# A change to a kernel

A Trainium2 kernel in raw Bass. Each change is traced through the code before it is run; then its result is given, and at the end why.

## The inputs

From the reference program:

~~~python
kernel_name = 'mk_macaron_d2_jaxref_r4_8089a6'
~~~

The reference program's inputs, by name, type and shape:

~~~text
L0_attn_x: float32 [4, 1024, 256]
L0_attn_wq: float32 [256, 256]
L0_attn_wk: float32 [256, 256]
L0_attn_wv: float32 [256, 256]
L0_attn_wgq: float32 [256, 128]
L0_attn_wgk: float32 [256, 128]
L0_attn_wgv: float32 [256, 128]
L0_attn_r_out_w: float32 [128, 256]
L0_attn_gate_local_w: float32 [16, 16]
L0_attn_gate_remote_w: float32 [16, 16]
L0_attn_w_out: float32 [256, 256]
L0_ffn_w1: float32 [1024, 256]
L0_ffn_b1: float32 [1024]
L0_ffn_w2: float32 [256, 1024]
L0_ffn_b2: float32 [256]
L1_attn_w_qkv: float32 [768, 256]
L1_attn_w_proj: float32 [256, 256]
L1_attn_b_proj: float32 [256]
L1_attn_rpe_q_table: float32 [16, 16, 63]
L1_attn_rpe_k_table: float32 [16, 16, 63]
L1_attn_rpe_v_table: float32 [16, 63, 16]
L1_ffn_weight: float32 [256, 256]
L1_ffn_ln_gamma: float32 [256]
L1_ffn_ln_beta: float32 [256]
~~~

## The kernel

This version passes the check below. Parts that the changes do not touch are left out, as marked.

~~~python
import numpy as np
import concourse.bass as bass
from concourse import mybir
from contextlib import ExitStack
F32 = mybir.dt.float32
F16 = mybir.dt.float16
ALU = mybir.AluOpType
ACT = mybir.ActivationFunctionType
AX = mybir.AxisListType
P = 128
B, S, D = 4, 1024, 256
NT = B * S // P
TPB = S // P
KD = D // P
HID = 1024
MH = HID // P
CT = 4
NC = NT // CT
CW = CT * P
ONE = 16
class Count:
    def __init__(self, sem, base=0, it=None, per=0):
        self.sem, self.k, self.it, self.per = sem, base, it, per
    def value(self):
        return ONE + self.k if self.it is None else ONE + self.it * self.per + self.k
def step(eng, ins, c):
    ins.then_inc(c.sem, 1)
    c.k += 1
    eng.wait_ge(c.sem, c.value())
def arm(sp, s):
    for x in s.values():
        sp.sem_inc(x, ONE)
def sems(nc, ctx, prefix, names):
    s = {n: nc.alloc_semaphore(f"{prefix}_{n}") for n in names.split()}
    def clear():
        with nc.Block() as block:
            @block.sync
            def _(sp):
                for x in s.values():
                    sp.sem_clear(x)
        for x in s.values():
            nc.release_semaphore(x)
    ctx.callback(clear)
    return s
STW = 1 + 4 * 6 + 4 * 2
def token_stats(nc, dve, rows, st, mv_out, n, c):
    sums = st[:, 1:25].rearrange("p (t s) -> p t s", t=4)
    agg = st[:, 25:33].rearrange("p (t s) -> p t s", t=4)
    for t in range(n):
        last = nc.vector.bn_stats(sums[:, t, :], rows[:, t, :])
    step(dve, last, c)
    nc.vector.memset(st[:, 0:1], 0.0)
    for t in range(n):
        last = nc.vector.bn_aggr(agg[:, t, :], sums[:, t, :])
    step(dve, last, c)
    step(dve, nc.vector.tensor_scalar(mv_out, agg[:, 0:n, :], 1.0, None, ALU.mult), c)
def prep_phase(nc, G, A):
    with ExitStack() as ctx:
        sb = lambda n, s, d=F32: ctx.enter_context(nc.sbuf_tensor(n, s, d))
# ... lines 60 to 68 left out
        pt = ctx.enter_context(nc.psum_tensor("pt0", [P, 4, 512], F32))
        pa = ctx.enter_context(nc.psum_tensor("pa0", [P, 512], F32))
# ... lines 71 to 73 left out
        def _(sp):
            arm(sp, s)
            sp.dma_start(G.x[:, :, :], A["x"].rearrange("b (t p) d -> p (b t) d", p=P)).then_inc(s["x_in"], 16)
            sp.dma_start(w1n[:, :, :], A["w1"].rearrange("(m p) d -> p m d", p=P)).then_inc(s["w1_in"], 16)
            sp.dma_start(w2n[:, :, :], A["w2"].rearrange("(k p) h -> p k h", p=P)).then_inc(s["w2_in"], 16)
            sp.dma_start(G.b1[:, :], A["b1"].rearrange("(m p) -> p m", p=P),
                         allow_slow_non_contiguous=True).then_inc(s["b_in"], 16)
            sp.dma_start(G.b2h[:, :], A["b2"].partition_broadcast(P)).then_inc(s["b_in"], 16)
            sp.wait_ge(s["b_in"], ONE + 32)
        @block.gpsimd
        def _(pool):
            nc.gpsimd.memset(G.ident[:, :], 0.0).then_inc(s["zero"], 1)
            nc.gpsimd.memset(G.ones[:, :], 1.0).then_inc(s["ones"], 1)
            pool.wait_ge(s["zero"], ONE + 1)
            nc.gpsimd.affine_select(out=G.ident[:, :], in_=G.ident[:, :], compare_op=ALU.not_equal, fill=1.0,
                                    base=0, pattern=[[-1, P]], channel_multiplier=1).then_inc(s["ident"], 1)
# ... lines 90 to 92 left out
            def do(ins):
                step(dve, ins, c)
            def sign(w, out, n):
                flat = pos[:, 0:n]
                do(nc.vector.tensor_scalar(flat, w, 0.0, None, ALU.is_lt))
                do(nc.vector.scalar_tensor_tensor(out, w, 0.0, flat, ALU.is_gt, ALU.subtract))
# ... lines 99 to 147 left out
def ffn_phase(nc, G, r):
    with ExitStack() as ctx:
        sb = lambda n, s, d=F32: ctx.enter_context(nc.sbuf_tensor(f"f{r}_{n}", s, d))
        ps = lambda n, s: ctx.enter_context(nc.psum_tensor(f"f{r}_{n}", s, F32))
# ... lines 152 to 167 left out
        OUT_PER = 7
        @block.sync
        def _(sp):
            arm(sp, s)
        @block.scalar
        def _(act):
            act.wait_ge(s["eps"], ONE + 1)
            nc.scalar.activation(sd[:, :], G.mv[:, :, 1], ACT.Sqrt, bias=eps[:, :]).then_inc(s["sd"], 1)
            with act.Fori(0, NC) as i:
                for k in range(KD):
                    act.wait_ge(s["xT"], ONE + i * KD + k + 1)
                    if k == 0:
                        act.wait_ge(s["H"], ONE + i * MH)
                    nc.scalar.activation(xhi[:, k, :], psT[:, k, :], ACT.Copy).then_inc(s["xhi"], 1)
                for m in range(MH):
                    act.wait_ge(s["H"], ONE + i * MH + m + 1)
# ... lines 184 to 188 left out
                    if m >= 2:
                        act.wait_ge(s["Y"], ONE + i * MH + m - 1)
                    nc.scalar.activation(hhi[:, m % 2, :], h[:, m % 2, :], ACT.Copy).then_inc(s["hhi"], 1)
        @block.vector
        def _(dve):
# ... lines 194 to 223 left out
            def hidden(i, m):
                if m < 2:
                    pe.wait_ge(s["h"], ONE + i * MH)
                else:
                    pe.wait_ge(s["h"], ONE + i * MH + m - 1)
                for k in range(KD):
                    for part, x in enumerate((xhi, xlo)):
                        last = nc.tensor.matmul(psH[:, m % 2, :], G.sw1T[:, k, m * P:m * P + P], x[:, k, :],
                                                start=(k + part == 0), stop=(k == KD - 1 and part == 1))
                last.then_inc(s["H"], 1)
            def down(i, m):
                pe.wait_ge(s["hlo"], ONE + i * MH + m + 1)
                for t in range(CT):
                    for part, x in enumerate((hhi, hlo)):
                        last = nc.tensor.matmul(psY[:, t, 0:D], x[:, m % 2, t * P:t * P + P], G.sw2T[:, m, :],
                                                start=(m + part == 0), stop=(m == MH - 1 and part == 1))
                last.then_inc(s["Y"], 1)
# ... lines 241 to 255 left out
NEG = -1e30
WIN = 64
NH, HD = 16, 16
HQ = NH // 4
LH, NL = 8, 64
CHUNK = S // NL
LW = 192
def rstd_phase(nc, G, name, eps_value):
    with ExitStack() as ctx:
        sd = ctx.enter_context(nc.sbuf_tensor(f"{name}_sd", [P, NT], F32))
        eps = ctx.enter_context(nc.sbuf_tensor(f"{name}_eps", [P, 1], F32))
# ... lines 267 to 269 left out
        def _(sp):
            arm(sp, s)
        @block.scalar
        def _(act):
            act.wait_ge(s["eps"], ONE + 1)
            nc.scalar.activation(sd[:, :], G.mv[:, :, 1], ACT.Sqrt, bias=eps[:, :]).then_inc(s["sd"], 1)
        @block.vector
        def _(dve):
            step(dve, nc.vector.memset(eps[:, :], eps_value), Count(s["eps"]))
            dve.wait_ge(s["sd"], ONE + 1)
            step(dve, nc.vector.reciprocal(G.rstd[:, :], sd[:, :]), Count(s["rstd"]))
def local_phase(nc, G, A):
    rstd_phase(nc, G, "a0n", 1e-5)
    with ExitStack() as ctx:
        sb = lambda n, s, d=F32: ctx.enter_context(nc.sbuf_tensor(f"a0_{n}", s, d))
        ps = lambda n, s: ctx.enter_context(nc.psum_tensor(f"a0_{n}", s, F32))
# ... lines 286 to 299 left out
        QT = sb("QT", [P, HQ, S])
        KT = sb("KT", [P, HQ, P + S])
        V = sb("V", [P, TPB, D])
        GQT = sb("GQT", [P, 2, S])
        GKT = sb("GKT", [P, 2, NL])
        GV = sb("GV", [P, LH // 2, 32])
# ... lines 306 to 312 left out
        PT = sb("PT", [P, 2, 1024])
# ... lines 314 to 323 left out
        R = ps("R", [P, 4, 512])
        Z = ps("Z", [P, 4, 512])
# ... lines 326 to 328 left out
        PROJ = ([("q", m, c) for c in range(2) for m in range(HQ)] + [("k", m, c) for c in range(2) for m in range(HQ)]
                + [("gq", m, c) for m in range(2) for c in range(2)] + [("v", t, 0) for t in range(0, TPB, 2)]
                + [("g", 0, 0), ("gate", 0, 0)])
        NPJ = len(PROJ)
        UNITS = [(t, hq) for t in range(TPB) for hq in range(HQ)]
        NU = len(UNITS)
        def pj_done(i, j):
            return i * ((NPJ + 1) // 2) + (j + 2) // 2, i * (NPJ // 2) + (j + 1) // 2
# ... lines 337 to 353 left out
        NWIN = 16 * (8 + 4 + 2 * NH)
# ... lines 355 to 393 left out
        def _(act):
            copy = lambda o_, i_: nc.scalar.activation(o_, i_, ACT.Copy)
            with act.Fori(0, B) as i:
# ... lines 397 to 403 left out
                for u in range(NU + 1):
# ... lines 405 to 414 left out
                    if u >= 1:
                        v = u - 1
                        act.wait_ge(s["T"], ONE + 2 * (i * NU + v) + 1)
                        if v >= 2:
                            act.wait_ge(s["O"], ONE + i * NU + v - 1)
                        copy(PT[:, v % 2, 0:512], Z[:, 0, :]).then_inc(s["PTa"], 1)
                for g in range(2):
                    if g == 0:
# ... lines 423 to 439 left out
        def _(dve):
            copy = lambda o_, i_: nc.vector.tensor_copy(o_, i_)
            def do(ins, name, value):
                ins.then_inc(s[name], 1)
                dve.wait_ge(s[name], ONE + value)
            dve.wait_ge(s["masks"], ONE + 1)
            with dve.Fori(0, B) as i:
# ... lines 447 to 461 left out
                for u in range(NU + 2):
# ... lines 463 to 473 left out
                    if 1 <= u <= NU:
                        v = u - 1
                        dve.wait_ge(s["T"], ONE + 2 * (i * NU + v) + 2)
                        if v >= 2:
                            dve.wait_ge(s["O"], ONE + i * NU + v - 1)
                        copy(PT[:, v % 2, 512:1024], Z[:, 1, :]).then_inc(s["PTd"], 1)
                    if u >= 2:
                        v = u - 2
# ... lines 482 to 536 left out
        def _(pe):
            pe.wait_ge(s["w_in"], ONE + NWIN)
            pe.wait_ge(s["masks"], ONE + 1)
            mm = nc.tensor.matmul
            with pe.Fori(0, B) as i:
                pe.wait_ge(s["xn"], ONE + i * TPB + TPB)
# ... lines 543 to 551 left out
                for j, (kind, m, c) in enumerate(PROJ):
# ... lines 553 to 556 left out
                    for k in range(KD):
                        fl = dict(start=k == 0, stop=k == KD - 1)
                        cols = slice(c * 512, c * 512 + 512)
                        if kind in ("q", "k", "gq"):
                            w = {"q": wq, "k": wk, "gq": wgq}[kind]
                            ins = mm(bank, w[:, k, 4 * m:4 * m + 4, :].rearrange("p h d -> p (h d)"), xT[:, k, cols], **fl)
                    if kind == "v":
                        for t in (m, m + 1):
                            for k in range(KD):
                                ins = mm(bank[:, (t - m) * D:(t - m) * D + D], xT[:, k, t * P:t * P + P], wv[:, k, :],
                                         start=k == 0, stop=k == KD - 1)
                    if kind == "g":
                        pe.wait_ge(s["pooled"], ONE + i * 3 + 3)
                        for mg in range(2):
                            for k in range(KD):
                                ins = mm(bank[:, mg * NL:mg * NL + NL],
                                         wgk[:, k, 4 * mg:4 * mg + 4, :].rearrange("p h d -> p (h d)"), xp[:, k, 0, :],
                                         start=k == 0, stop=k == KD - 1)
                        for k in range(KD):
                            ins = mm(bank[:, P:2 * P], xp[:, k, :, :].rearrange("p a n -> p (a n)"), wgv[:, k, :],
                                     start=k == 0, stop=k == KD - 1)
                    if kind == "gate":
                        for t in range(TPB):
                            for mq in range(HQ):
                                ins = mm(bank[:, t * 32:t * 32 + 32], QT[:, mq, t * P:t * P + P],
                                         gates[:, mq, :, :].rearrange("p a h -> p (a h)"),
                                         start=mq == 0, stop=mq == HQ - 1)
# ... lines 584 to 587 left out
                for u in range(NU + 2):
                    if u < NU:
# ... lines 590 to 592 left out
                        for c in range(4):
                            rows = slice(32 * c, 32 * c + HD)
                            ins = mm(R[:, c, 0:LW],
                                     QT[rows, hq, t * P:t * P + P], KT[rows, hq, t * P + WIN:t * P + WIN + LW],
                                     start=True, stop=True)
# ... lines 598 to 609 left out
                    if u >= 2:
# ... lines 611 to 616 left out
                        for c in range(4):
                            cols = slice((4 * hq + c) * HD, (4 * hq + c) * HD + HD)
                            if t > 0:
                                mm(Z[:, 2, c * HD:c * HD + HD], PT[:, v % 2, c * 256:c * 256 + P], V[:, t - 1, cols],
                                   start=True, stop=False)
                            ins = mm(Z[:, 2, c * HD:c * HD + HD], PT[:, v % 2, c * 256 + P:c * 256 + 256], V[:, t, cols],
                                     start=t == 0, stop=True)
                        ins.then_inc(s["O"], 1)
                pe.wait_ge(s["norm"], ONE + i * NU + NU)
                for g in range(2):
# ... lines 627 to 629 left out
                    for t in tiles:
# ... lines 631 to 633 left out
                        for h in range(LH):
                            rows = slice(32 * (h % 4), 32 * (h % 4) + HD)
                            at = (2 * q + h // 4) * NL
                            ins = mm(R[:, h % 4, at:at + NL], GQT[rows, h // 4, t * P:t * P + P],
                                     GKT[rows, h // 4, :], start=True, stop=True)
                        ins.then_inc(s["lS"], 1)
# ... lines 640 to 647 left out
                    for t in tiles:
# ... lines 649 to 651 left out
                        for a in range(LH // 2):
                            ins = mm(R[:, q, a * 32:a * 32 + 32], slT[:, q, a * P:a * P + P], GV[:, a, :],
                                     start=True, stop=True)
                        ins.then_inc(s["C"], 1)
# ... lines 656 to 659 left out
                    for t in tiles:
                        q, n = t % 4, i * TPB + t + 1
                        pe.wait_ge(s["Dev"], ONE + n)
                        mm(R[:, q, 0:D], remT[:, q, :], wr[:, :], start=True, stop=True).then_inc(s["E"], 1)
                    for t in tiles:
                        q, n = t % 4, i * TPB + t + 1
# ... lines 666 to 669 left out
                    for t in tiles:
                        q, n = t % 4, i * TPB + t + 1
                        pe.wait_ge(s["Fev"], ONE + n)
                        for k in range(KD):
                            ins = mm(R[:, q, 0:D], oT[:, q, k * P:k * P + P], wo[:, k, :],
                                     start=k == 0, stop=k == KD - 1)
                        ins.then_inc(s["out"], 1)
def bit_phase(nc, G, A, r, out=None):
    rstd_phase(nc, G, f"b{r}n", 1e-5)
    QB, CLIP = 128.0, float(np.float32(128.0 - 1e-5))
    with ExitStack() as ctx:
        sb = lambda n, sh, d=F32: ctx.enter_context(nc.sbuf_tensor(f"b{r}_{n}", sh, d))
        ps = lambda n, sh: ctx.enter_context(nc.psum_tensor(f"b{r}_{n}", sh, F32))
# ... lines 683 to 708 left out
        OUT_PER = 5
        @block.sync
        def _(sp):
            arm(sp, s)
            sp.dma_start(w[:, :, :], A["weight"].rearrange("(k p) d -> p k d", p=P)).then_inc(s["w_in"], 16)
            sp.dma_start(gm[:, :], A["gamma"].partition_broadcast(P)).then_inc(s["gb_in"], 16)
            sp.dma_start(bt[:, :], A["beta"].partition_broadcast(P)).then_inc(s["gb_in"], 16)
            sp.wait_ge(s["gb_in"], ONE + 32)
        @block.gpsimd
        def _(pool):
            pool.wait_ge(s["wsum"], ONE + 1)
            nc.gpsimd.partition_all_reduce(wall[:, :], wsum[:, :], P, bass.bass_isa.ReduceOp.add).then_inc(s["wall"], 1)
            pool.wait_ge(s["max1"], ONE + 1)
            nc.gpsimd.partition_all_reduce(gall[:, :], pmax[:, :], P, bass.bass_isa.ReduceOp.max).then_inc(s["gmax"], 1)
        @block.scalar
        def _(act):
            act.wait_ge(s["var"], ONE + 1)
            nc.scalar.activation(scl[:, :], tmp[:, :], ACT.Sqrt, bias=eps3[:, :]).then_inc(s["sd"], 1)
            with act.Fori(0, NC) as i:
                for k in range(KD):
                    act.wait_ge(s["xT"], ONE + i * KD + k + 1)
                    nc.scalar.activation(xhi[:, k, :], psT[:, k, :], ACT.Copy).then_inc(s["xhi"], 1)
        @block.vector
        def _(dve):
            c = Count(s["prep"])
            def do(ins):
                step(dve, ins, c)
# ... lines 736 to 752 left out
            with dve.Fori(0, NT) as t:
                cl = Count(s["prep"], base, t, 4)
                row = xn[:, t, :]
                step(dve, nc.vector.tensor_scalar(row, G.x[:, t, :], G.mv[:, t, 0:1], scl[:, bass.ds(t, 1)],
                                                  ALU.subtract, ALU.mult), cl)
                step(dve, nc.vector.tensor_tensor(row, row, gm[:, :], ALU.mult), cl)
                step(dve, nc.vector.tensor_tensor(row, row, bt[:, :], ALU.add), cl)
                step(dve, nc.vector.tensor_reduce(tmax[:, bass.ds(t, 1)], row, AX.X, ALU.max,
                                                  apply_absolute_value=True), cl)
            step(dve, nc.vector.tensor_reduce(pmax[:, :], tmax[:, :], AX.X, ALU.max), Count(s["max1"]))
# ... lines 763 to 768 left out
            with dve.Fori(0, NC) as i:
                cl = Count(s["xq"], 0, i, 2)
                dve.wait_ge(s["xT"], ONE + i * KD)
                step(dve, nc.vector.tensor_scalar(xq[:, :, :], xn[:, bass.ds(i * CT, CT), :], gi[:, :], CLIP,
                                                  ALU.mult, ALU.min), cl)
                step(dve, nc.vector.tensor_scalar(xq[:, :, :], xq[:, :, :], -CLIP, None, ALU.max), cl)
# ... lines 775 to 779 left out
                co = Count(s["out"], 0, i, OUT_PER)
                rows = G.x[:, bass.ds(i * CT, CT), :]
                step(dve, nc.vector.scalar_tensor_tensor(y[:, :, :], psY[:, :, 0:D], osc[:, :], rows, ALU.mult, ALU.add), co)
                step(dve, nc.vector.tensor_scalar(rows, y[:, :, :], 1.0, None, ALU.mult), co)
                token_stats(nc, dve, y, st, G.mv[:, bass.ds(i * CT, CT), :], CT, co)
                assert co.k == OUT_PER
        @block.tensor
# ... lines 787 to 803 left out
NM = 63
HALF = NM // 2
BW = 96
GW = 192
KPAD = B * S + 64
YW = 128
KQ = 70
PADW = 32 + S + 32
VW = HD + 1
LT, LV = 2, 3
def rel_phase(nc, G, A):
    rstd_phase(nc, G, "a1n", 1e-5)
    with ExitStack() as ctx:
        sb = lambda n, sh, d=F32: ctx.enter_context(nc.sbuf_tensor(f"a1_{n}", sh, d))
        V = sb("V", [P, NT, NH, VW])
# ... lines 819 to 822 left out
        QKD = nc.dram_tensor("a1_qk", [4, D, B * S], F16, kind="Internal").ap()
        END = nc.dram_tensor("a1_ends", [2, 2, 32, B * S], F16, kind="Internal").ap()
        GD = nc.dram_tensor("a1_bias", [B * S, NH, BW], F32, kind="Internal").ap()
        PW = nc.dram_tensor("a1_band", [B * S, NH, GW], F32, kind="Internal").ap()
        with ExitStack() as parts:
            psb = lambda n, sh, d=F32: parts.enter_context(nc.sbuf_tensor(f"a1_{n}", sh, d))
            QH = psb("QH", [P, KD, B * S], F16)
            QL = psb("QL", [P, KD, B * S], F16)
            KH = psb("KH", [P, KD, KPAD], F16)
            KL = psb("KL", [P, KD, KPAD], F16)
# ... lines 833 to 836 left out
def rel_project(nc, G, A, V, wpT, BDv, rvd, rv62, QH, QL, KH, KL, tabs, QKD, END):
    with ExitStack() as ctx:
        sb = lambda n, sh, d=F32: ctx.enter_context(nc.sbuf_tensor(f"a1p_{n}", sh, d))
        ps = lambda n, sh: ctx.enter_context(nc.psum_tensor(f"a1p_{n}", sh, F32))
# ... lines 841 to 859 left out
        def _(sp):
# ... lines 861 to 877 left out
            with sp.Fori(0, B) as b:
                for half in range(2):
                    sp.wait_ge(s["Elo"], ONE + b * 4 + half * 2 + 2)
                    for n in range(2):
                        sp.dma_start(END[n, :, :, bass.ds(b * S + half * CW, CW)].rearrange("l e t -> e l t"),
                                     ehl[:, n, :, :]).then_inc(s["e_out"], 16)
            sp.wait_ge(s["Qlo"], ONE + 4 * NC)
# ... lines 885 to 907 left out
        def _(act):
            with act.Fori(0, B) as b:
                for half in range(2):
                    n = b * 2 + half
                    for k in range(KD):
                        act.wait_ge(s["xT"], ONE + n * KD + k + 1)
                        nc.scalar.activation(xT[:, k, :], psT[:, k, :], ACT.Copy).then_inc(s["xTev"], 1)
                    for m in range(4):
                        act.wait_ge(s["Q"], ONE + n * 4 + m + 1)
                        act.wait_ge(s["E"], ONE + n * 2)
                        nc.scalar.activation(qf[:, m, :], psQ[:, m, :], ACT.Copy,
                                             scale=0.25 if m < 2 else 1.0).then_inc(s["Qf"], 1)
                    for t in range(CT):
                        act.wait_ge(s["V"], ONE + n * CT + t + 1)
                        nc.scalar.activation(V[:, n * CT + t, :, 0:HD],
                                             psQ[:, t, 0:D].rearrange("p (h d) -> p h d", h=NH),
                                             ACT.Copy).then_inc(s["Vev"], 1)
        @block.vector
        def _(dve):
            c = Count(s["tab"])
            def do(ins):
                step(dve, ins, c)
# ... lines 930 to 957 left out
            with dve.Fori(0, B) as b:
                for half in range(2):
                    n = b * 2 + half
                    dve.wait_ge(s["xT"], ONE + n * KD)
                    for t in range(CT):
                        nc.vector.tensor_scalar(xn[:, t, :], G.x[:, n * CT + t, :], G.mv[:, n * CT + t, 0:1],
                                                G.rstd[:, bass.ds(n * CT + t, 1)], ALU.subtract,
                                                ALU.mult).then_inc(s["xn"], 1)
                    for m in range(4):
                        dve.wait_ge(s["Qf"], ONE + n * 4 + m + 1)
                        if m < 2:
                            hi, lo = (a[:, m, bass.ds(n * CW, CW)] for a in (QH, QL))
                        else:
                            hi, lo = (a[:, m - 2, bass.ds(n * CW + 32, CW)] for a in (KH, KL))
                        ins = nc.vector.tensor_scalar(hi, qf[:, m, :], 1.0, None, ALU.mult)
                        ins.then_inc(s["Qhi"], 1)
# ... lines 974 to 983 left out
        def _(pe):
            mm = nc.tensor.matmul
            pe.wait_ge(s["w_in"], ONE + 32)
            for g in range(4):
# ... lines 988 to 994 left out
            with pe.Fori(0, B) as b:
                for half in range(2):
# ... lines 997 to 1005 left out
                    for m in range(4):
                        for k in range(KD):
                            ins = mm(psQ[:, m, :], wT[:, k, m * P:m * P + P], xT[:, k, :], start=k == 0, stop=k == KD - 1)
                        ins.then_inc(s["Q"], 1)
                    for t in range(CT):
                        pe.wait_ge(s["Qf"], ONE + n * 4 + t + 1)
                        for k in range(KD):
                            ins = mm(psQ[:, t, 0:D], xT[:, k, t * P:t * P + P], wT[:, k, 2 * D:3 * D],
                                     start=k == 0, stop=k == KD - 1)
                        ins.then_inc(s["V"], 1)
                    pe.wait_ge(s["Elo"], ONE + n * 2)
                    for m in range(2):
                        for k in range(KD):
                            ins = mm(psE[0:32, m, :], BDu[:, m, k, :, :].rearrange("p e h -> p (e h)"), qf[:, 2 * m + k, :],
                                     start=k == 0, stop=k == KD - 1)
                        ins.then_inc(s["E"], 1)
def rel_bias(nc, QH, QL, KH, KL, tabs, GD):
    with ExitStack() as ctx:
        Gt = ctx.enter_context(nc.sbuf_tensor("a1b_G", [P, 2, 32, 2, BW], F32))
        pq = ctx.enter_context(nc.psum_tensor("a1b_q", [P, 4, 512], F32))
        pk = ctx.enter_context(nc.psum_tensor("a1b_k", [P, 4, 512], F32))
        s = sems(nc, ctx, "a1b", "q qev k kev out0 out1")
        block = ctx.enter_context(nc.Block())
        TQH, TQL, TKH, TKL = tabs
        QB_, KB_ = 16, 12
        @block.sync
        def _(sp):
            arm(sp, s)
            with sp.Fori(0, KD) as m:
                for pair in range(4):
                    sp.wait_ge(s["kev"], ONE + (m * 4 + pair + 1) * KB_)
                    sp.dma_start(GD[:, bass.ds(8 * m + 2 * pair, 2), :].rearrange("(p r) h x -> p r (h x)", r=32),
                                 Gt[:, pair % 2, :, :, :].rearrange("p r h x -> p r (h x)")).then_inc(s[f"out{pair % 2}"], 16)
            for n in range(2):
                sp.wait_ge(s[f"out{n}"], ONE + 16 * 4)
        @block.scalar
        def _(act):
            with act.Fori(0, KD) as m:
                for pair in range(4):
                    n = m * 4 + pair
                    for r in range(QB_):
                        act.wait_ge(s[f"out{pair % 2}"], ONE + 16 * (m * 2 + pair // 2))
                        act.wait_ge(s["q"], ONE + n * QB_ + r + 1)
                        nc.scalar.activation(Gt[:, pair % 2, 2 * r:2 * r + 2, :, :].rearrange("p r h x -> p (r h x)"),
                                             pq[:, r % 4, 0:4 * BW], ACT.Copy).then_inc(s["qev"], 1)
        @block.vector
        def _(dve):
            with dve.Fori(0, KD) as m:
                for pair in range(4):
                    n = m * 4 + pair
                    for x in range(KB_):
                        dve.wait_ge(s["k"], ONE + n * KB_ + x + 1)
                        dve.wait_ge(s["qev"], ONE + (n + 1) * QB_)
                        for h in range(2):
                            g = Gt[:, pair % 2, :, h, 8 * x:8 * x + 8]
                            ins = nc.vector.tensor_tensor(
                                g, pk[:, x % 4, :].rearrange("p (x h r) -> p h r x", x=8, h=2)[:, h, :, :], g, ALU.add)
                        ins.then_inc(s["kev"], 1)
        @block.tensor
        def _(pe):
            mm = nc.tensor.matmul
            with pe.Fori(0, KD) as m:
                for pair in range(4):
                    n = m * 4 + pair
                    hs = slice(2 * pair, 2 * pair + 2)
                    for r in range(QB_):
# ... lines 1072 to 1075 left out
                        for e in range(2):
                            tok = 2 * r + e
                            for p, (a, w) in enumerate(((QH, TQH), (QL, TQH), (QH, TQL))):
                                ins = mm(pq[:, r % 4, 2 * BW * e:2 * BW * e + 2 * BW],
                                         a[:, bass.ds(m, 1), tok:tok + 32 * (P - 1) + 1:32].rearrange("p k t -> p (k t)"),
                                         w[:, bass.ds(m, 1), hs, 31 - tok:31 - tok + BW].rearrange("p k h x -> p (k h) x"),
                                         start=p == 0, stop=p == 2)
                        ins.then_inc(s["q"], 1)
                    for x in range(KB_):
# ... lines 1085 to 1088 left out
                        for e in range(8):
                            key = 8 * x + e
                            for p, (a, w) in enumerate(((KH, TKH), (KL, TKH), (KH, TKL))):
                                ins = mm(pk[:, x % 4, 64 * e:64 * e + 64],
                                         a[:, bass.ds(m, 1), key:key + 32 * (P - 1) + 1:32].rearrange("p k t -> p (k t)"),
                                         w[:, bass.ds(m, 1), hs, BW - 1 - key:BW - 1 - key + 32].rearrange("p k h x -> p (k h) x"),
                                         start=p == 0, stop=p == 2)
                        ins.then_inc(s["k"], 1)
def skewed(PW, I):
    pitch = NH * GW
    return bass.AP(PW.tensor, I * P * pitch + 1, [[S * pitch, B], [pitch + 1, P], [GW, NH], [1, 64]])
def rel_attend(nc, G, A, V, wpT, BDv, rvd, rv62, QKD, END, GD, PW):
    with ExitStack() as ctx:
        sb = lambda n, sh, d=F32: ctx.enter_context(nc.sbuf_tensor(f"a1c_{n}", sh, d))
        ps = lambda n, sh: ctx.enter_context(nc.psum_tensor(f"a1c_{n}", sh, F32))
# ... lines 1104 to 1109 left out
        lowf = sb("lowf", [P, P])
        Vs = sb("Vs", [P, 2, 2, TPB, VW])
        spare = sb("spare", [P, 1])
        nb = sb("nb", [P, 2])
        Pb = sb("Pb", [P, 4, PADW])
        PT = sb("PT", [P, 2, TPB, P])
# ... lines 1116 to 1118 left out
        RS = sb("RS", [P, TPB, NH])
        SD = sb("SD", [P, TPB, NH])
        XOT = sb("XOT", [P, TPB, NH // 2, P])
        Dt = sb("Dt", [P, TPB, NH, 64])
        DT = sb("DT", [P, NH // 2, P])
# ... lines 1124 to 1130 left out
        SP = ps("S", [P, 2, S])
        DG = ps("DG", [P, 512])
        TP = ps("T", [P, 2, 512])
        OP = ps("O", [P, 512])
        s = sems(nc, ctx, "a1c", "const qin0 qin1 gin0 gin1 bp_in S sel bias shift exp pw0 pw1 pw2 pw3 T Tev O Oev diag coll vals "
                 "din Dtr Dev Otr Dm comb Xtr Xev proj fin xz pools")
        block = ctx.enter_context(nc.Block())
        NS = 2 * TPB
        FIN = 11
        QIN, GIN = 16 * 16, 16 * 4
        TPT = NH // 2
        @block.sync
        def _(sp):
# ... lines 1144 to 1146 left out
            with sp.Fori(0, B) as b:
                with sp.Fori(0, TPT) as hp:
                    turn = b * TPT + hp
                    for hh in range(2):
                        h, toks = hp * 2 + hh, bass.ds(b * S, S)
                        rows = bass.ds(h * HD, HD)
                        inc = s[f"qin{hh}"]
                        sp.wait_ge(s["S"], ONE + turn * NS - TPB * (1 - hh))
                        for d in range(2):
                            for p in range(2):
                                at = 32 * d + 16 * p
                                sp.dma_start(Qs[at:at + HD, hh, :], QKD[p, rows, toks]).then_inc(inc, 16)
                                for K in (KLt, KRt):
                                    sp.dma_start(K[at:at + HD, hh, :], QKD[2 + d, rows, toks]).then_inc(inc, 16)
                        for e, K in enumerate((KLt, KRt)):
                            end = bass.ds(h + NH * e, 1)
                            sp.dma_start(Qs[64 + 2 * e:66 + 2 * e, hh, :],
                                         END[0, :, end, toks].rearrange("l e t -> (l e) t")).then_inc(inc, 16)
                            sp.dma_start(K[68:70, hh, :],
                                         END[1, :, end, toks].rearrange("l e t -> (l e) t")).then_inc(inc, 16)
                        sp.wait_ge(s["bias"], ONE + turn * NS - TPB * (1 - hh))
                        for g in range(4):
                            src = GD[toks, bass.ds(h, 1), :].rearrange("(i g r) h x -> g r i (h x)", g=4, r=32)
                            sp.dma_start(Gw[32 * g:32 * g + 32, hh, :, 32 * g:32 * g + BW],
                                         src[g]).then_inc(s[f"gin{hh}"], 16)
            sp.wait_ge(s["bp_in"], ONE + 16)
        @block.gpsimd
        def _(pool):
# ... lines 1175 to 1179 left out
            nc.gpsimd.memset(Gw[:, :, :, :], 0.0)
            nc.gpsimd.memset(XOT[:, :, :, :], 0.0)
            nc.gpsimd.memset(Vs[:, :, :, :, :], 0.0)
            step(pool, nc.gpsimd.memset(upf[:, :], 1.0), c)
            step(pool, nc.gpsimd.affine_select(out=KLt[:, :, :], in_=KLt[:, :, :], compare_op=ALU.is_ge, fill=0.0,
                                               base=65, pattern=[[0, 2], [0, S]], channel_multiplier=-1), c)
            step(pool, nc.gpsimd.affine_select(out=KRt[:, :, :], in_=KRt[:, :, :], compare_op=ALU.is_ge, fill=0.0,
                                               base=-66, pattern=[[0, 2], [0, S]], channel_multiplier=1), c)
            nc.gpsimd.affine_select(out=upf[:, :], in_=upf[:, :], compare_op=ALU.is_gt, fill=0.0, base=0,
                                    pattern=[[1, P]], channel_multiplier=-1).then_inc(s["const"], 1)
        FIRST, REST = range(LV), range(LV, NS + LV)
        @block.scalar
        def _(act):
            def steps(b, hp, ks, more):
                T = b * TPT + hp
                for k in ks:
                    if k >= LT and (k - LT < NS or more):
                        v = T * NS + k - LT
                        for half in range(2):
                            act.wait_ge(s["T"], ONE + 2 * v + half + 1)
                            if half == 0:
                                act.wait_ge(s["O"], ONE + v - 1)
                            nc.scalar.activation(PT[:, (k - LT) % 2, 4 * half:4 * half + 4, :].rearrange("p j q -> p (j q)"),
                                                 TP[:, half, :], ACT.Copy).then_inc(s["Tev"], 1)
                    if k < NS or more:
                        n = T * NS + k
                        act.wait_ge(s["shift"], ONE + n + 1)
                        act.wait_ge(s["T"], ONE + (n - 3) * 2)
                        act.wait_ge(s["diag"], ONE + n - 3)
                        act.wait_ge(s[f"pw{k % 4}"], ONE + 16 * (T * 4 + k // 4))
                        if k % TPB == 0:
                            act.wait_ge(s["coll"], ONE + 2 * T + k // TPB - 1)
                        nc.scalar.activation(Pb[:, k % 4, 32:32 + S], SP[:, k % 2, :], ACT.Exp,
                                             bias=nb[:, k % 2:k % 2 + 1],
                                             accum_out=rsl[:, k % NS:k % NS + 1]).then_inc(s["exp"], 1)
                    if k < NS or more:
                        act.wait_ge(s["exp"], ONE + n + 1)
                        I = k % TPB
                        act.dma_start(PW[bass.ds(b * S + I * P, P), bass.ds(hp * 2 + k // TPB, 1), :],
                                      Pb[:, k % 4, I * P:I * P + GW].unsqueeze(1)).then_inc(s[f"pw{k % 4}"], 16)
                    if k >= LV:
                        v = T * NS + k - LV
                        hh, I = (k - LV) // TPB, (k - LV) % TPB
                        act.wait_ge(s["O"], ONE + v + 1)
                        nc.scalar.activation(XOT[64 * hh:64 * hh + VW, I, bass.ds(hp, 1), :].rearrange("p a q -> p (a q)"),
                                             OP[64 * hh:64 * hh + VW, 0:P], ACT.Copy).then_inc(s["Oev"], 1)
            with act.Fori(0, B) as b:
                steps(b, 0, FIRST, True)
                with act.Fori(0, TPT - 1) as hp:
                    steps(b, hp, REST, True)
                steps(b, TPT - 1, REST, False)
                for q in range(4):
                    act.wait_ge(s[f"pw{q}"], ONE + 16 * 4 * TPT * (b + 1))
                for I in range(TPB):
                    act.dma_start(Dt[:, I, :, :], skewed(PW, I)[bass.ds(b, 1)].rearrange(
                        "b p h m -> (b p) h m")).then_inc(s["din"], 16)
                for I in range(TPB):
                    m = b * TPB + I
                    for half in range(2):
                        act.wait_ge(s["Dtr"], ONE + 2 * m + half + 1)
                        if half == 0:
                            act.wait_ge(s["Dm"], ONE + m)
                        nc.scalar.activation(DT[:, 4 * half:4 * half + 4, :].rearrange("p j q -> p (j q)"), TP[:, half, :],
                                             ACT.Copy).then_inc(s["Dev"], 1)
                    act.wait_ge(s["Xtr"], ONE + m + 1)
                    nc.scalar.activation(xoT[:, :], DG[:, 0:D], ACT.Copy).then_inc(s["Xev"], 1)
        @block.vector
        def _(dve):
            def do(ins, name, value):
                ins.then_inc(s[name], 1)
                dve.wait_ge(s[name], ONE + value)
            def steps(b, hp, ks, more):
                T = b * TPT + hp
                for k in ks:
                    if k < NS or more:
                        hh, I = k // TPB % 2, k % TPB
                        n = T * NS + k
                        p2 = k % 2
                        if I == 0:
                            dve.wait_ge(s[f"gin{hh}"], ONE + GIN * (T + k // NS + 1))
                        dve.wait_ge(s["S"], ONE + n + 1)
                        nc.vector.memset(spare[:, :], 0.0)
                        do(nc.vector.copy_predicated(SP[:, p2, I * P:I * P + P], upper[:, :], DG[:, 0:P]), "sel", n + 1)
                        w0, w1 = (32 if I == 0 else 0), (160 if I == TPB - 1 else GW)
                        band = SP[:, p2, I * P - 32 + w0:I * P - 32 + w1]
                        do(nc.vector.tensor_tensor(band, band, Gw[:, hh, I, w0:w1], ALU.add), "bias", n + 1)
                        dve.wait_ge(s["exp"], ONE + n - 1)
                        nc.vector.tensor_reduce(nb[:, p2:p2 + 1], SP[:, p2, :], AX.X, ALU.max,
                                                negate=True).then_inc(s["shift"], 1)
                    if k >= LT and (k - LT < NS or more):
                        v = T * NS + k - LT
                        I = (k - LT) % TPB
                        dve.wait_ge(s["exp"], ONE + v + 1)
                        dve.wait_ge(s["diag"], ONE + v)
                        nc.vector.tensor_tensor_reduce(out=junk[:, :], in0=Pb[:, (k - LT) % 4, 32 + I * P:32 + I * P + P],
                                                       in1=lowf[:, :], scale=1.0, scalar=0.0, op0=ALU.mult, op1=ALU.add,
                                                       accum_out=sdl[:, (k - LT) % NS:(k - LT) % NS + 1]
                                                       ).then_inc(s["diag"], 1)
                        if I == 0:
                            head, hh = T * 2 + (k - LT) // TPB, (k - LT) // TPB % 2
                            hv = hp * 2 + (k - LT) // TPB
                            dve.wait_ge(s["O"], ONE + v - TPB)
                            for one in range(2):
                                w = VW if one else HD
                                ins = nc.vector.tensor_scalar(Vs[:, hh, one, :, 0:w].unsqueeze(2),
                                                              V[:, bass.ds(b * TPB, TPB), bass.ds(hv, 1), 0:w], 1.0, None,
                                                              ALU.mult)
                            ins.then_inc(s["vals"], 1)
                        if I == TPB - 1:
                            head, hh = T * 2 + (k - LT) // TPB, (k - LT) // TPB
                            dve.wait_ge(s["diag"], ONE + v + 1)
                            for src, dst in ((rsl, RS), (sdl, SD)):
                                ins = nc.vector.tensor_scalar(dst[:, :, bass.ds(hp * 2 + hh, 1)],
                                                              src[:, hh * TPB:hh * TPB + TPB].unsqueeze(2), 1.0, None,
                                                              ALU.mult)
                            do(ins, "coll", head + 1)
            dve.wait_ge(s["const"], ONE + 1)
            nc.vector.tensor_copy(upper[:, :], upf[:, :])
            do(nc.vector.tensor_scalar(lowf[:, :], upf[:, :], -1.0, 1.0, ALU.mult, ALU.add), "xz", 1)
            with dve.Fori(0, B) as b:
                steps(b, 0, FIRST, True)
                with dve.Fori(0, TPT - 1) as hp:
                    steps(b, hp, REST, True)
                steps(b, TPT - 1, REST, False)
                for I in range(TPB):
                    m = b * TPB + I
                    cf = Count(s["fin"], I * FIN, b, TPB * FIN)
                    bc = lambda a: a.unsqueeze(2).to_broadcast([P, NH, HD])
                    f = lambda ins: step(dve, ins, cf)
                    sums = SP[:, I % 2, :].rearrange("p (h c) -> p h c", h=NH)
                    f(nc.vector.reciprocal(RS[:, I, :], RS[:, I, :]))
                    dve.wait_ge(s["Otr"], ONE + m + 1)
                    f(nc.vector.tensor_tensor(s0[:, :], sums[:, :, HD], SD[:, I, :], ALU.add))
                    f(nc.vector.tensor_tensor(t2[:, :, :], rvd[:, :, :], bc(s0[:, :]), ALU.mult))
                    f(nc.vector.tensor_tensor(t2[:, :, :], t2[:, :, :], sums[:, :, 0:HD], ALU.add))
                    dve.wait_ge(s["Dm"], ONE + m + 1)
                    f(nc.vector.tensor_tensor(t1[:, :, :], OP[:, 0:D].rearrange("p (h d) -> p h d", h=NH), t2[:, :, :], ALU.add))
                    f(nc.vector.tensor_tensor(t1[:, :, :], t1[:, :, :], bc(RS[:, I, :]), ALU.mult))
                    do(nc.vector.tensor_tensor(t1[:, :, :], t1[:, :, :], rv62[:, :, :], ALU.add), "comb", m + 1)
                    dve.wait_ge(s["proj"], ONE + m + 1)
                    f(nc.vector.tensor_tensor(row[:, 0, :], DG[:, D:2 * D], bp[:, :], ALU.add))
                    xrow = G.x[:, m, :]
                    f(nc.vector.tensor_tensor(row[:, 0, :], row[:, 0, :], xrow, ALU.add))
                    do(nc.vector.tensor_scalar(xrow, row[:, 0, :], 1.0, None, ALU.mult), "xz", 1 + m + 1)
                    token_stats(nc, dve, row, st, G.mv[:, bass.ds(m, 1), :], 1, cf)
                    assert cf.k == (I + 1) * FIN, cf.k
        @block.tensor
        def _(pe):
            mm = nc.tensor.matmul
            def steps(b, hp, ks, more):
                T = b * TPT + hp
                for k in ks:
                    if k < NS or more:
                        hh, I = k // TPB % 2, k % TPB
                        n = T * NS + k
                        if I == 0:
                            pe.wait_ge(s[f"qin{hh}"], ONE + QIN * (T + k // NS + 1))
                        pe.wait_ge(s["exp"], ONE + n - 1)
                        pe.wait_ge(s["sel"], ONE + n)
                        if ks is FIRST and k == 0:
                            pe.wait_ge(s["fin"], ONE + b * TPB * FIN)
                        q = Qs[:, hh, I * P:I * P + P]
                        edge = (I + 1) * P
                        cuts = [(KLt, 0, min(edge, 512)), (KLt, 512, edge), (KRt, edge, 512), (KRt, max(edge, 512), S)]
                        for K, lo, hi in cuts:
                            if lo < hi:
                                mm(SP[:, k % 2, lo:hi], q, K[:, hh, lo:hi], start=True, stop=True)
                        mm(DG[:, 0:P], q, KRt[:, hh, I * P:I * P + P], start=True, stop=True).then_inc(s["S"], 1)
                    if k >= LT and (k - LT < NS or more):
                        v = T * NS + k - LT
                        pe.wait_ge(s["exp"], ONE + v + 1)
                        for half in range(2):
                            pe.wait_ge(s["Tev"], ONE + 2 * v - 1 + half)
                            for q in range(4):
                                J = 4 * half + q
                                ins = nc.tensor.transpose(TP[:, half, q * P:q * P + P],
                                                          Pb[:, (k - LT) % 4, 32 + J * P:32 + J * P + P], G.ident[:, :])
                            ins.then_inc(s["T"], 1)
                    if k >= LV:
                        v = T * NS + k - LV
                        hh, I = (k - LV) // TPB, (k - LV) % TPB
                        pe.wait_ge(s["Tev"], ONE + 2 * v + 2)
                        pe.wait_ge(s["Oev"], ONE + v)
                        if I == 0:
                            pe.wait_ge(s["vals"], ONE + T * 2 + hh + 1)
                        for J in range(TPB):
                            ins = mm(OP[64 * hh:64 * hh + VW, 0:P], Vs[:, hh, int(J < I), J, :], PT[:, (k - LV) % 2, J, :],
                                     start=J == 0, stop=J == TPB - 1)
                        ins.then_inc(s["O"], 1)
            pe.wait_ge(s["const"], ONE + 1)
            with pe.Fori(0, B) as b:
                steps(b, 0, FIRST, True)
                with pe.Fori(0, TPT - 1) as hp:
                    steps(b, hp, REST, True)
                steps(b, TPT - 1, REST, False)
                pe.wait_ge(s["Oev"], ONE + (b + 1) * TPT * NS)
                pe.wait_ge(s["exp"], ONE + (b + 1) * TPT * NS)
                for I in range(TPB):
                    m = b * TPB + I
                    pe.wait_ge(s["fin"], ONE + (m - 1) * FIN)
                    for pair in range(NH // 2):
                        ins = nc.tensor.transpose(SP[:, I % 2, pair * P:pair * P + P], XOT[:, I, pair, :], G.ident[:, :])
                    ins.then_inc(s["Otr"], 1)
                    if I == 0:
                        pe.wait_ge(s["din"], ONE + 16 * TPB * (b + 1))
                    for half in range(2):
                        pe.wait_ge(s["Dev"], ONE + 2 * m - 1 + half)
                        for q in range(4):
                            pair = 4 * half + q
                            ins = nc.tensor.transpose(TP[:, half, q * P:q * P + P],
                                                      Dt[:, I, 2 * pair:2 * pair + 2, :].rearrange("p h m -> p (h m)"),
                                                      G.ident[:, :])
                        ins.then_inc(s["Dtr"], 1)
                    pe.wait_ge(s["Dev"], ONE + 2 * m + 2)
                    pe.wait_ge(s["comb"], ONE + m)
                    for pair in range(NH // 2):
                        ins = mm(OP[:, 32 * pair:32 * pair + 32], DT[:, pair, :], BDv[:, pair, :], start=True, stop=True)
                    ins.then_inc(s["Dm"], 1)
                    pe.wait_ge(s["comb"], ONE + m + 1)
                    pe.wait_ge(s["fin"], ONE + m * FIN)
                    x_out = t1[:, :, :].rearrange("p h d -> p (h d)")
                    for q in range(KD):
                        ins = nc.tensor.transpose(DG[:, q * P:q * P + P], x_out[:, q * P:q * P + P], G.ident[:, :])
                    ins.then_inc(s["Xtr"], 1)
                    pe.wait_ge(s["Xev"], ONE + m + 1)
                    for q in range(KD):
                        ins = mm(DG[:, D:2 * D], xoT[:, q * P:q * P + P], wpT[:, q, :], start=q == 0, stop=q == KD - 1)
                    ins.then_inc(s["proj"], 1)
class Globals:
    pass
def macaron_kernel(nc, A, out):
    with ExitStack() as ctx:
        sb = lambda n, s, d=F32: ctx.enter_context(nc.sbuf_tensor(n, s, d))
        G = Globals()
# ... lines 1414 to 1417 left out
        with ExitStack() as early:
            sb = lambda n, s, d=F32: early.enter_context(nc.sbuf_tensor(n, s, d))
# ... lines 1420 to 1431 left out
        s_out = ctx.enter_context(nc.semaphore("stored"))
        block = ctx.enter_context(nc.Block())
        @block.sync
        def _(sp):
            sp.dma_start(out.rearrange("b (t p) d -> p (b t) d", p=P), G.x[:, :, :]).then_inc(s_out, 16)
            sp.wait_ge(s_out, 16)
STOP = 99
PHASES = [lambda nc, G, A: ffn_phase(nc, G, 0), local_phase, lambda nc, G, A: ffn_phase(nc, G, 1),
          lambda nc, G, A: bit_phase(nc, G, A, 0),
          rel_phase, lambda nc, G, A: bit_phase(nc, G, A, 1)]
_INS = {'x': 'L0_attn_x', 'wq': 'L0_attn_wq', 'wk': 'L0_attn_wk', 'wv': 'L0_attn_wv', 'wgq': 'L0_attn_wgq',
# ... lines 1443 to 1447 left out
def kernel(**inputs):
# ... lines 1449 to 1454 left out
    for short, name in _INS.items():
        a = _np.ascontiguousarray(inputs[name])
        arrays[f"in_{name}_dram"] = a
        aps[short] = nc.dram_tensor(f"in_{name}_dram", a.shape, _mybir.dt.from_np(a.dtype), kind="ExternalInput").ap()
    out = nc.dram_tensor("out_0_dram", (4, 1024, 256), _mybir.dt.float32, kind="ExternalOutput").ap()
# ... lines 1460 to 1464 left out
~~~

## The check

Each version is built for the chip and then run in the instruction-level simulator with its race detector on. The run must end, and the outputs must be finite and agree with the reference within bounds. A version can fail by a data race, a semaphore race, a deadlock, NaN or inf, wrong values, a read of memory that it has not written, or a refusal by the build. The simulator fills memory that was never written with NaN and refuses most reads of bytes that still belong to an earlier tile.

## Change 1, to the kernel above

~~~diff
--- before.py
+++ after.py
@@ -1222,7 +1222,7 @@
                         hh, I = (k - LV) // TPB, (k - LV) % TPB
                         act.wait_ge(s["O"], ONE + v + 1)
                         nc.scalar.activation(XOT[64 * hh:64 * hh + VW, I, bass.ds(hp, 1), :].rearrange("p a q -> p (a q)"),
-                                             OP[64 * hh:64 * hh + VW, 0:P], ACT.Copy).then_inc(s["Oev"], 1)
+                                             OP[64 * hh:64 * hh + VW, (k - LV) % 2 * P:(k - LV) % 2 * P + P], ACT.Copy).then_inc(s["Oev"], 1)
             with act.Fori(0, B) as b:
                 steps(b, 0, FIRST, True)
                 with act.Fori(0, TPT - 1) as hp:
@@ -1359,11 +1359,11 @@
                         v = T * NS + k - LV
                         hh, I = (k - LV) // TPB, (k - LV) % TPB
                         pe.wait_ge(s["Tev"], ONE + 2 * v + 2)
-                        pe.wait_ge(s["Oev"], ONE + v)
+                        pe.wait_ge(s["Oev"], ONE + v - 1)
                         if I == 0:
                             pe.wait_ge(s["vals"], ONE + T * 2 + hh + 1)
                         for J in range(TPB):
-                            ins = mm(OP[64 * hh:64 * hh + VW, 0:P], Vs[:, hh, int(J < I), J, :], PT[:, (k - LV) % 2, J, :],
+                            ins = mm(OP[64 * hh:64 * hh + VW, (k - LV) % 2 * P:(k - LV) % 2 * P + P], Vs[:, hh, int(J < I), J, :], PT[:, (k - LV) % 2, J, :],
                                      start=J == 0, stop=J == TPB - 1)
                         ins.then_inc(s["O"], 1)
             pe.wait_ge(s["const"], ONE + 1)
~~~

### Trace

1. The diff, in order.
 - Hunk 1 (scalar `steps`): the evacuation of `OP` into `XOT` reads columns `(k - LV) % 2 * P` and the next 128, instead of `0:P`.
 - Hunk 2 (tensor `steps`): the `Oev` wait drops from `ONE + v` to `ONE + v - 1`. The PV matmuls write columns 0:128 or 128:256 of `OP` by the same parity.

2. Shapes. `OP = ps("O", [P, 512])` is F32, so a row is 2048 bytes: exactly one PSUM bank. Parity 0 is bytes 0..511 and parity 1 is bytes 512..1023, both in that bank. Rows are `64 * hh` to `64 * hh + 16`, so quadrant 0 for hh=0 and quadrant 2 for hh=1. The matmul output and ScalarE's fp32 read are both legal.

3. Do the parities agree between writer and reader? Here LT=2, LV=3, NS=16. `k - LV` runs 0..15 over k=3..18, and both sides use the same expression. NS is even, so parity alternates across trips too: turn 0 ends on 15 (parity 1) and turn 1 starts on 0 (parity 0). They agree.

4. Are the bytes themselves reused too early? PV of v needs `Oev` at ONE+v-1, meaning evacuations 0..v-2 are complete. For v=0 the target is ONE-1, met at once; for v=1, ONE; for v=2, ONE+1, evacuation 0 done, which is the last reader of parity 0. Byte overlap is closed by `pe.wait_ge(s["Oev"], ONE + v - 1)`.

5. Does `start=True` hurt the other half? It clears written-bits over the whole bank in the quadrants written, not data. Group v-1 finished before v on the same queue, and ScalarE's read ignores the bits. No harm to values.

6. Is evacuation v-1 ordered before PV of v by anything else? ScalarE step k does the PT copy of k-2, then exp k, then evacuation k-3. Evacuation v-1 therefore comes at k=v+2, after `Tev` of v and after exp index v+2.
 TensorE does PV of v at k=v+3. Its waits by then are:
 - `exp` at ONE+n-1 with n=v+3, so exp up to index v+1;
 - `sel` at ONE+v+3, VectorE's selection up to index v+2;
 - transposes of v+1: `exp` at ONE+v+2 (index v+1) and `Tev` at most ONE+2v+2 (copy v);
 - PV itself: `Tev` at ONE+2v+2, then `Oev` at ONE+v-1.
 None requires exp index v+2, let alone the evacuation behind it.

7. Could VectorE's chain carry it through `sel`? At step n=v+2, `sel` precedes `dve.wait_ge(s["exp"], ONE + n - 1)`. The earlier step v+1 waits only for exp up to index v-1. The PE's `sel` wait thus brings no knowledge of evacuation v-1. `qin`, `vals` and `coll` do not bring it either: `vals` follows an `O` wait, not an `Oev` wait.

8. Middle trip, T=0, v=5, hh=0. ScalarE at k=7 has copied PT of 5, does exp 7, then reads `OP[0:17, 0:128]` for v=4. TensorE at k=8 holds `Tev` at ONE+12 and `Oev` at ONE+4, and writes `OP[0:17, 128:256]`. The columns differ, but bank and quadrant are the same, and nothing orders the two. The Trainium skill on PSUM says a TensorE write and a ScalarE read on one bank and quadrant collide even at disjoint columns, with an error and corrupted reads. The earlier `Oev` target of ONE+v was exactly what excluded this.

9. First trips: v=1 waits `Oev` ONE only, while evacuation 0 may be reading; already exposed. At hh changes (v=8) the quadrants are 0 and 2, so that one pair is free. The last pair, v=15 with 14, is exposed again.

10. The tail: `pe.wait_ge(s["Oev"], ONE + (b + 1) * TPT * NS)` precedes `Dm` writing `OP[:, 0:D]`. For the next b, the `fin` wait at FIRST k=0 covers VectorE's read of `OP[:, 0:D]`, whose columns now include parity 1. Closed.

11. Deadlock: one wait is weaker and none is added. `Oev`, once SP has armed it, has a single incrementing engine in order, so no semaphore ambiguity appears.

12. Weighing: values, bits and bytes hold, yet PV of v and evacuation of v-1 share a bank and quadrant unordered on nearly every step. The forecast is a PSUM bank conflict. The remaining doubt is whether the detector reports unordered bank sharing when byte ranges are disjoint.

Verdict before the run: it fails with a data race (chance of passing: 10 in 100).

### Result

The version failed with a data race.

~~~text
PsumBankConflict: PSUM bank conflict (core 0): Activation READ(a1c_O) and the earlier PE WRITE(a1c_O) both use PSUM bank 7, partitions 0-31, and nothing orders them: the earlier instruction is PE instruction #8901 and engine Activation is only synchronized with PE instructions through #8881.
Prior Instruction I-48466 :  PE Matmult out=[dt.float32@a1c_O_set+128:[[512, 17], [1, 128]]] in=[dt.float32@a1c_PT_set+1920:[[2048, 128], [1, 128]], dt.float32@a1c_Vs_set+119:[[544, 128], [1, 17]]] start_tensor_calc=False stop_tensor_calc=True tile_size=(128, 32) tile_position=(0, 0)  update:S[a1c_O]++1
Current Instruction I-41207 : ACT Activation out=[dt.float32@a1c_XOT_set:R[Activation_tmp_41205][[8192, 17], [1, 128]]] in=[dt.float32@a1c_O_set:[[512, 17], [1, 128]], 0, 1, 0] func=ActivationFunctionType.Copy  update:S[a1c_Oev]++1
~~~

## Trying a fix

Steps 6 and 8 found it: PE #8901 writes `a1c_O` at +128 while Activation, synchronized through #8881, reads offset 0; both use bank 7, partitions 0-31. With all eight banks allocated, a repair must give the parities separate quadrants.

~~~diff
--- before.py
+++ after.py
@@ -1222,6 +1222,7 @@
                         hh, I = (k - LV) // TPB, (k - LV) % TPB
                         act.wait_ge(s["O"], ONE + v + 1)
-                        nc.scalar.activation(XOT[64 * hh:64 * hh + VW, I, bass.ds(hp, 1), :].rearrange("p a q -> p (a q)"),
-                                             OP[64 * hh:64 * hh + VW, (k - LV) % 2 * P:(k - LV) % 2 * P + P], ACT.Copy).then_inc(s["Oev"], 1)
+                        at = 64 * hh + 32 * (I % 2)
+                        nc.scalar.activation(XOT[at:at + VW, I, bass.ds(hp, 1), :].rearrange("p a q -> p (a q)"),
+                                             OP[at:at + VW, (k - LV) % 2 * P:(k - LV) % 2 * P + P], ACT.Copy).then_inc(s["Oev"], 1)
             with act.Fori(0, B) as b:
                 steps(b, 0, FIRST, True)
@@ -1307,5 +1308,5 @@
                     bc = lambda a: a.unsqueeze(2).to_broadcast([P, NH, HD])
                     f = lambda ins: step(dve, ins, cf)
-                    sums = SP[:, I % 2, :].rearrange("p (h c) -> p h c", h=NH)
+                    sums = SP[:, I % 2, :].rearrange("p (h c) -> p h c", h=NH)[:, :, 32 * (I % 2):32 * (I % 2) + VW]
                     f(nc.vector.reciprocal(RS[:, I, :], RS[:, I, :]))
                     dve.wait_ge(s["Otr"], ONE + m + 1)
@@ -1364,5 +1365,6 @@
                             pe.wait_ge(s["vals"], ONE + T * 2 + hh + 1)
                         for J in range(TPB):
-                            ins = mm(OP[64 * hh:64 * hh + VW, (k - LV) % 2 * P:(k - LV) % 2 * P + P], Vs[:, hh, int(J < I), J, :], PT[:, (k - LV) % 2, J, :],
+                            at = 64 * hh + 32 * (I % 2)
+                            ins = mm(OP[at:at + VW, (k - LV) % 2 * P:(k - LV) % 2 * P + P], Vs[:, hh, int(J < I), J, :], PT[:, (k - LV) % 2, J, :],
                                      start=J == 0, stop=J == TPB - 1)
                         ins.then_inc(s["O"], 1)
~~~

Successive products use quadrants 0, 1 within one head and 2, 3 within the other, so product v never shares a quadrant with evacuation v-1. `Oev` at `ONE + v - 1` covers v-2 and older. `XOT` keeps the same partitions, its other rows stay zero, and `sums` follows the shift after transposition. Counts and space are unchanged. The small risk is output placement at partition 96 or the chained slice. Chance of passing: 90 in 100.

The patched version passed the check.

The run passed and confirms that parity-separated quadrants, with `XOT` and `sums` following, remove the reported conflict; the patched version was not run on a chip. The patch cures the fault without adding order. `ONE + v - 1` stays, so the intended overlap is kept. The parity columns also remain, though the quadrants alone would now separate neighbouring steps. The "must" of the try holds only for a repair that keeps the weaker wait and adds no other order between the two accesses: restoring `ONE + v` would also order the two accesses. `XOT` keeps the same partitions as `OP`, not as before the patch: for odd `I` both now start 32 higher. The edits were tested only together, and the printed code shows no further place to mend.

## Why change 1 failed

The deciding rule, from the Trainium skill's PSUM page and the message, is ordering by bank and 32-partition quadrant, not by bytes. Before the change, `pe.wait_ge(s["Oev"], ONE + v)` kept each product behind the preceding evacuation. A chip could be harmed too, whenever the two accesses overlap in time: that page measures a TensorE write against a ScalarE read at disjoint columns of one bank and quadrant as a collision error, with mostly wrong data for the reader.

The trace in hindsight. The forecast was right. Step 8 decided it, and steps 6 and 7 show that no other semaphore supplies the order; their counts hold on recomputation.

Step 9 names only the free pair at v=8. The pair of v=15 and the next turn's v=0 also uses quadrants 2 and 0, which leaves 14 of 16 pairs exposed per turn and still fits "nearly every step".

The failing run settles the doubt in step 12: the checker reports unordered sharing of a bank and partitions even when the columns are disjoint.

To carry over. When a change double-buffers a PSUM tile and weakens the wait that guards its reuse, check that the two halves lie in different banks or different 32-partition quadrants, or that another wait still orders the two engines' accesses; disjoint columns of one bank and quadrant do not separate the accesses of two engines.
